# A change to a kernel

A Trainium2 kernel in Tile. Each change is traced through the code before it is run; then its result is given, and at the end why.

## The inputs

From the reference program:

~~~python
kernel_name = 'mk_adj_preln_d2_adj_1024_4aee23'
def setup_inputs(seed: int = 0):
    np.random.seed(seed)
    _w = jnp.asarray
    def _rec_inputs():
        import jax
        import jax.numpy as jnp
        _gk = jax.random.key(seed)
        x = -0.0003929 + 0.9999 * jax.random.normal(jax.random.fold_in(_gk, 1), (32, 512, 1024), jnp.float32)
        _a = jax.random.bernoulli(jax.random.fold_in(_gk, 2), 0.015625, (512, 512))
        _a = jnp.logical_or(_a, jnp.swapaxes(_a, -1, -2))
        _a = jnp.logical_or(_a, jnp.eye(512, dtype=bool))
        _af = _a.astype(jnp.float32)
        _af = _af * jax.random.uniform(jax.random.fold_in(_gk, 3), (512, 512), jnp.float32, 0.05, 0.198159)
        adj = _af
        return x, adj
    x, adj = _rec_inputs()
    def _L0_gnn_setup():
        import jax, jax.numpy as jnp
        import numpy as np
        NEG_SLOPE = 0.01
        key = jax.random.key(seed)
        k1, k2, k3, k4, k5 = jax.random.split(key, 5)
        B, C, N, O = (32, 512, 1024, 512)
        x = jax.random.normal(k1, (B, C, N), dtype=jnp.float32)
        wq = jax.random.normal(k2, (C,), dtype=jnp.float32) * (1.0 / np.sqrt(C))
        wk = jax.random.normal(k3, (C,), dtype=jnp.float32) * (1.0 / np.sqrt(C))
        wm = jax.random.normal(k4, (O, C), dtype=jnp.float32) * (1.0 / np.sqrt(C))
        bm = jax.random.normal(k5, (O,), dtype=jnp.float32) * 0.01
        return {'x': x, 'wq': wq, 'wk': wk, 'wm': wm, 'bm': bm}
    _L0_gnn_all = _L0_gnn_setup()
    _L0_gnn_in = {k: v for k, v in _L0_gnn_all.items() if k in ('wq', 'wk', 'bm', )}
    del _L0_gnn_all
    def _L1_gnn_setup():
        import jax, jax.numpy as jnp
        import numpy as np
        DIM = 199
        K_HOP = 3
        def _khop_support(n, k):
            A = np.eye(n, dtype=np.float64)
            idx = np.arange(n)
            A[idx, (idx + 1) % n] = 1.0
            A[(idx + 1) % n, idx] = 1.0
            S = np.linalg.matrix_power(A, k)
            return (S > 0).astype(np.float32)
        key = jax.random.key(seed)
        kx, kk = jax.random.split(key)
        batch, n, f = (256, DIM, 1024)
        x = jax.random.normal(kx, (batch, n, f), dtype=jnp.float32)
        support = jnp.asarray(_khop_support(n, K_HOP))
        limit = float(np.sqrt(6.0 / (n + n)))
        kernel = jax.random.uniform(kk, (n, n), minval=-limit, maxval=limit, dtype=jnp.float32)
        bias = jnp.zeros((f,), dtype=jnp.float32)
        return {'x': x, 'support': support, 'kernel': kernel, 'bias': bias}
    _L1_gnn_all = _L1_gnn_setup()
    _L1_gnn_in = {k: v for k, v in _L1_gnn_all.items() if k in ('bias', )}
    del _L1_gnn_all
    return {
        "x": x,
        "adj": adj,
        "L0_gnn_wq": _L0_gnn_in["wq"],
        "L0_gnn_wk": _L0_gnn_in["wk"],
        "L0_gnn_bm": _L0_gnn_in["bm"],
        "L1_gnn_bias": _L1_gnn_in["bias"],
    }
~~~

## The kernel

This version passes the check below.

~~~python
from contextlib import ExitStack
import concourse.bass as bass
import concourse.tile as tile
from concourse import mybir
from concourse.bass import ts
from concourse.masks import make_identity, make_lower_triangular, make_upper_triangular
from concourse._compat import with_exitstack
F32 = mybir.dt.float32
BF16 = mybir.dt.bfloat16
U32 = mybir.dt.uint32
AF = mybir.ActivationFunctionType
ALU = mybir.AluOpType
AX = mybir.AxisListType
P = 128
HALF = 512
SLOPE = 0.01
EPS = 1e-5
DATA = 126
PAIRS = 63
QUAD = 32
ROUND = 12582912.0
FAR = -1.0e30
ORDER = (4, 3, 5, 2, 6, 1, 7, 0, 8)
DONE = mybir.DependencyInfo(mybir.DependencyClass.Sync, mybir.DependencyReason.DATA)
@with_exitstack
def kernel_body(
    ctx: ExitStack,
    tc: tile.TileContext,
    x: bass.AP,
    adj: bass.AP,
    wq: bass.AP,
    wk: bass.AP,
    bm: bass.AP,
    bias: bass.AP,
    out: bass.AP,
):
    nc = tc.nc
    B, C, N = x.shape
    NC = C // P
    NN = N // P
    NH = N // HALF
    NB = N // DATA + 1
    NQ = N * QUAD // P
    W = C + 1
    HP = P // 2
    const = ctx.enter_context(tc.tile_pool(name="const", bufs=1))
    xp = ctx.enter_context(tc.tile_pool(name="xp", bufs=7))
    yp = ctx.enter_context(tc.tile_pool(name="yp", bufs=8))
    hp = ctx.enter_context(tc.tile_pool(name="hp", bufs=NC))
    vp = ctx.enter_context(tc.tile_pool(name="vp", bufs=6))
    vsp = ctx.enter_context(tc.tile_pool(name="vsp", bufs=5))
    tp = ctx.enter_context(tc.tile_pool(name="tp", bufs=3))
    gp = ctx.enter_context(tc.tile_pool(name="gp", bufs=1))
    wp = ctx.enter_context(tc.tile_pool(name="wp", bufs=1))
    sp = ctx.enter_context(tc.tile_pool(name="sp", bufs=2))
    dr = ctx.enter_context(tc.tile_pool(name="dr", bufs=1, space=bass.MemoryType.DRAM))
    ps = ctx.enter_context(tc.tile_pool(name="ps", bufs=2, space=bass.MemoryType.PSUM))
    ps_s = ctx.enter_context(tc.tile_pool(name="ps_s", bufs=1, space=bass.MemoryType.PSUM))
    adjn = gp.tile([P, NC, C], F32, tag="G", name="adjn")
    nc.sync.dma_start(adjn, adj.rearrange("(r p) c -> p r c", p=P))
    wqk = const.tile([P, NC, QUAD], F32, name="wqk")
    nc.vector.memset(wqk, 0.0)
    nc.scalar.dma_start(wqk[:, :, 0], wq.rearrange("(c p) -> p c", p=P))
    nc.scalar.dma_start(wqk[:, :, 1], wk.rearrange("(c p) -> p c", p=P))
    bm_sb = const.tile([P, NC], F32, name="bm_sb")
    nc.scalar.dma_start(bm_sb, bm.rearrange("(c p) -> p c", p=P))
    bias_sb = const.tile([P, N], F32, name="bias_sb")
    nc.scalar.dma_start(bias_sb, bias.partition_broadcast(P))
    ident = const.tile([P, P], F32, name="ident")
    make_identity(nc, ident)
    before = const.tile([P, P], F32, name="before")
    make_lower_triangular(nc, before, diag=False)
    low = vp.tile([P, P], F32, tag="v", name="low")
    make_lower_triangular(nc, low, diag=True)
    up = vp.tile([P, P], F32, tag="v", name="up")
    make_upper_triangular(nc, up, diag=False)
    mask_a = const.tile([P, HP], F32, name="mask_a")
    nc.vector.tensor_copy(mask_a[0:HP, :], before[0:HP, 0:HP])
    nc.vector.tensor_copy(mask_a[HP:P, :], low[HP:P, HP:P])
    mask_b = const.tile([P, HP], F32, name="mask_b")
    nc.vector.tensor_copy(mask_b[0:HP, :], up[0:HP, 0:HP])
    nc.vector.tensor_copy(mask_b[HP:P, :], up[HP:P, HP:P])
    nc.vector.memset(mask_b[:, 0:1], 1.0)
    ones = const.tile([P, HP], F32, name="ones")
    nc.vector.memset(ones, 1.0)
    eps_sb = const.tile([P, 1], F32, name="eps_sb")
    nc.vector.memset(eps_sb, EPS)
    nbm = const.tile([P, NC], F32, name="nbm")
    nc.vector.tensor_scalar(nbm, bm_sb, -1.0, None, ALU.mult)
    vds = [dr.tile([NB * P, W], F32, name=f"vd_{i}") for i in range(2)]
    tds = [dr.tile([NB * HP, 3 * W], F32, name=f"td_{i}") for i in range(2)]
    qds = [dr.tile([P // QUAD, NQ], F32, name=f"qd_{i}") for i in range(2)]
    pad = vp.tile([P, W], F32, tag="v", name="pad")
    nc.vector.memset(pad, 0.0)
    nc.vector.memset(pad[:, C : C + 1], FAR)
    for i in range(2):
        for h in range(NB):
            nc.sync.dma_start(vds[i][ts(h, P), :], pad)
    wmT = const.tile([P, NC, C], F32, name="wmT")
    for c in range(NC):
        pt = ps.tile([P, HALF], F32, tag="mm", name=f"pt_{c}")
        for o in range(NC):
            nc.tensor.transpose(pt[:, ts(o, P)], adjn[:, o, ts(c, P)], ident)
        nc.vector.tensor_copy(wmT[:, c, :], pt)
    wsq = const.tile([P, NC, C], F32, name="wsq")
    nc.gpsimd.tensor_tensor(wsq, adjn, adjn, ALU.mult)
    steps = []
    def at(t, f, *args):
        steps.append((t, len(steps), f, args))
    class Batch:
        pass
    def load(s, c):
        t = xp.tile([P, N], F32, tag="x", name=f"x_{s.b}_{c}")
        nc.sync.dma_start(t, x[s.b, ts(c, P), :])
        s.x[c] = t
    def reload(s, c):
        t = yp.tile([P, N], F32, tag="y", name=f"y_{s.b}_{c}")
        nc.sync.dma_start(t, x[s.b, ts(c, P), :])
        s.x[c] = t
    def shift(s, c):
        nc.gpsimd.tensor_scalar(s.x[c], s.x[c], bm_sb[:, c : c + 1], 1.0, ALU.add, ALU.mult)
    def stats(s, layer, c):
        if c == 0:
            s.mv = sp.tile([P, NC, 2], F32, tag=f"mv{layer}", name=f"mv{layer}_{s.b}")
        st = sp.tile([P, NH, 6], F32, tag=f"st{layer}", name=f"st{layer}_{s.b}_{c}")
        for i in range(NH):
            nc.vector.bn_stats(st[:, i, :], s.x[c][:, ts(i, HALF)])
        nc.vector.bn_aggr(s.mv[:, c, :], st.rearrange("p i s -> p (i s)"))
    def norm(s, layer):
        s.std = sp.tile([P, NC], F32, tag=f"std{layer}", name=f"std{layer}_{s.b}")
        nc.scalar.activation(s.std, s.mv[:, :, 1], AF.Sqrt, bias=eps_sb)
    def slopes(s, layer):
        s.rstd = sp.tile([P, NC], F32, tag=f"rstd{layer}", name=f"rstd{layer}_{s.b}")
        nc.vector.reciprocal(s.rstd, s.std)
        s.nmr = sp.tile([P, NC], F32, tag=f"nmr{layer}", name=f"nmr{layer}_{s.b}")
        nc.vector.scalar_tensor_tensor(s.nmr, s.mv[:, :, 0], -1.0, s.rstd, ALU.mult, ALU.mult)
        s.h = []
    def relu(s, layer, c):
        h = s.x[c]
        if layer == 1:
            h = hp.tile([P, N], F32, tag="h", name=f"h_{s.b}_{c}")
        nc.scalar.activation(
            h, s.x[c], AF.Relu, bias=s.nmr[:, c : c + 1], scale=s.rstd[:, c : c + 1]
        )
        s.h.append(h)
        if layer == 1:
            nc.gpsimd.tensor_tensor(s.x[c], s.x[c], bias_sb, ALU.add)
    def scores(s):
        pq = ps_s.tile([P, NQ], F32, tag="small", name=f"pq_{s.b}")
        for c in range(NC):
            for g in range(P // QUAD):
                nc.tensor.matmul(
                    pq[ts(g, QUAD), :], wqk[:, c, :], s.h[c][:, ts(g, NQ)],
                    start=(c == 0), stop=(c == NC - 1),
                )
        s.qr = wp.tile([P, NQ], F32, tag="junk", name=f"qr_{s.b}")
        nc.vector.tensor_copy(s.qr, pq)
        qd = qds[s.b % 2]
        nc.sync.dma_start(qd, s.qr[0:P:QUAD, :])
        s.qrow = wp.tile([P, N], F32, tag="qrow", name=f"qrow_{s.b}")
        nc.sync.dma_start(s.qrow, qd.rearrange("g n -> (g n)").partition_broadcast(P))
    def columns(s):
        pr = ps_s.tile([P, NQ // P, P], F32, tag="small", name=f"pr_{s.b}")
        for i in range(NQ // P):
            nc.tensor.transpose(pr[:, i, :], s.qr[:, ts(i, P)], ident)
        s.qk = sp.tile([P, 2, NN], F32, tag="qk", name=f"qk_{s.b}")
        for t in range(2):
            nc.vector.tensor_copy(
                s.qk[:, t, :].rearrange("p (g i) -> p g i", i=NQ // P),
                pr.rearrange("p i (g r) -> p g i r", r=QUAD)[:, :, :, t],
            )
    def factors(s):
        qmax = sp.tile([P, 1], F32, tag="qmax", name=f"qmax_{s.b}")
        nc.vector.tensor_reduce(qmax, s.qrow, AX.X, ALU.max)
        s.nq = sp.tile([P, 2], F32, tag="nq", name=f"nq_{s.b}")
        nc.vector.tensor_scalar(s.nq[:, 0:1], qmax, -1.0, None, ALU.mult)
        nc.vector.tensor_scalar(s.nq[:, 1:2], qmax, -SLOPE, None, ALU.mult)
        s.top = sp.tile([P, NN], F32, tag="top", name=f"top_{s.b}")
        nc.vector.tensor_scalar(s.top, s.qk[:, 1, :], qmax, 0.0, ALU.add, ALU.max)
        s.B = sp.tile([P, NN], F32, tag="B", name=f"B_{s.b}", bufs=4)
        nc.scalar.activation(s.B, s.top, AF.Exp, scale=SLOPE - 1.0)
        s.cnt = sp.tile([P, 3, NN], F32, tag="cnt", name=f"cnt_{s.b}")
        s.sgn = sp.tile([P, NN], F32, tag="sgn", name=f"sgn_{s.b}")
    def rank(s, j):
        qc = s.qk[:, 0, j : j + 1]
        junk = wp.tile([P, N], BF16, tag="junk", name=f"junk_{s.b}_{j}")
        first = 0.0
        if j:
            nc.vector.tensor_scalar(
                junk[:, 0 : j * P], s.qrow[:, 0 : j * P], qc, None, ALU.is_le, ALU.add,
                accum_out=s.cnt[:, 0, j : j + 1],
            )
            first = s.cnt[:, 0, j : j + 1]
        nc.vector.tensor_scalar(
            junk[:, j * P :], s.qrow[:, j * P :], qc, first, ALU.is_lt, ALU.add,
            accum_out=s.cnt[:, 1, j : j + 1],
        )
        nc.vector.scalar_tensor_tensor(
            junk[:, ts(j, P)], s.qrow[:, ts(j, P)], qc, before, ALU.is_equal, ALU.mult,
            accum_out=s.cnt[:, 2, j : j + 1],
        )
    def lower(s, j):
        junk = wp.tile([P, N], BF16, tag="junk2", name=f"junk2_{s.b}_{j}")
        nc.scalar.activation(
            junk, s.qrow, AF.Sign, bias=s.qk[:, 1, j : j + 1], accum_out=s.sgn[:, j : j + 1]
        )
    def pairs(rk, name, s):
        n = rk.shape[1]
        pair = sp.tile([P, n], F32, tag=f"pair{name}", name=f"pair{name}_{s.b}")
        nc.vector.tensor_scalar(pair, rk, 0.5, -0.25, ALU.mult, ALU.add)
        nc.vector.tensor_scalar(pair, pair, ROUND, -ROUND, ALU.add, ALU.add)
        block = sp.tile([P, n], F32, tag=f"block{name}", name=f"block{name}_{s.b}")
        nc.vector.tensor_scalar(
            block, pair, 1.0 / PAIRS, 0.5 / PAIRS - 0.5, ALU.mult, ALU.add
        )
        nc.vector.tensor_scalar(block, block, ROUND, -ROUND, ALU.add, ALU.add)
        return pair, block
    def to_rows(s, i):
        n = NN // 2
        j = slice(i * n, i * n + n)
        rk = sp.tile([P, n], F32, tag="rk", name=f"rk_{s.b}_{i}")
        nc.vector.tensor_tensor(rk, s.cnt[:, 1, j], s.cnt[:, 2, j], ALU.add)
        pair, block = pairs(rk, "q", s)
        nc.vector.tensor_scalar(rk, rk, float(HP), 1.0, ALU.mult, ALU.add)
        nc.vector.scalar_tensor_tensor(rk, pair, 1.0 - P, rk, ALU.mult, ALU.add)
        s.idx[i] = sp.tile([P, n], U32, tag="idx", name=f"idx_{s.b}_{i}", bufs=4)
        nc.vector.scalar_tensor_tensor(s.idx[i], block, HP + 1.0, rk, ALU.mult, ALU.add)
    def from_rows(s):
        rk = sp.tile([P, NN], F32, tag="rk2", name=f"rk2_{s.b}")
        nc.vector.tensor_scalar(rk, s.sgn, -0.5, N / 2.0, ALU.mult, ALU.add)
        nc.vector.tensor_scalar(rk, rk, ROUND, -ROUND, ALU.add, ALU.add)
        pair, block = pairs(rk, "r", s)
        s.idg = sp.tile([P, NN], U32, tag="idg", name=f"idg_{s.b}", bufs=3)
        nc.vector.scalar_tensor_tensor(s.idg, pair, 1.0, block, ALU.add, ALU.add)
        nc.vector.scalar_tensor_tensor(rk, pair, -2.0, rk, ALU.mult, ALU.add)
        s.arg = sp.tile([P, 2, NN], F32, tag="arg", name=f"arg_{s.b}", bufs=3)
        nc.vector.tensor_scalar(s.arg[:, 0, :], rk, SLOPE - 1.0, 1.0, ALU.mult, ALU.add)
        nc.vector.tensor_tensor(rk, rk, s.top, ALU.mult)
        nc.vector.tensor_scalar(rk, rk, SLOPE - 1.0, None, ALU.mult)
        nc.vector.scalar_tensor_tensor(
            s.arg[:, 1, :], s.arg[:, 0, :], s.nq[:, 0:1], rk, ALU.mult, ALU.add
        )
    def value(s, j):
        pv = ps.tile([P, HALF], F32, tag="mm", name=f"pv_{s.b}_{j}")
        for c in range(NC):
            nc.tensor.matmul(
                pv, s.h[c][:, ts(j, P)], wmT[:, c, :], start=(c == 0), stop=(c == NC - 1)
            )
        s.pv[j] = pv
    def spread(s, j):
        v = vp.tile([P, W], F32, tag="v", name=f"v_{s.b}_{j}")
        nc.scalar.copy(v[:, 0:C], s.pv.pop(j))
        s.v[j] = v
    def scatter(s, j):
        v = s.v.pop(j)
        nc.gpsimd.tensor_copy(v[:, C:W], s.qk[:, 0, j : j + 1])
        i = nc.gpsimd.indirect_dma_start(
            vds[s.b % 2][:, :],
            bass.IndirectOffsetOnAxis(ap=s.idx[j // 4][:, j % 4 : j % 4 + 1], axis=0),
            v[:, :], None,
        )
        for k in s.sc:
            tc.declare_no_dep(
                i.ins, k, query=mybir.DependencyQuery.ANY_SYNC, reason="ranks differ, so rows do"
            )
        s.sc.append(i.ins)
    def fetch(s):
        for i in range(0, NB, 3):
            t = vsp.tile([P, 3, W], F32, tag="vs", name=f"vs_{s.b}_{i}")
            for n in range(3):
                h = ORDER[i + n]
                s.vs[h] = t[:, n, :]
                d = nc.sync.dma_start(t[:, n, :], vds[s.b % 2][ts(h, P), :])
                for k in s.sc:
                    tc.add_manual_dep(d.ins, k.name, DONE, reason="any of them may hold a row")
    def keep(s):
        td = tds[s.b % 2]
        for h in range(NB):
            nc.sync.dma_start(td[ts(h, HP), 2 * W :], s.vs[h][0:HP, :])
    def weights(s):
        q = sp.tile([P, 2, NB], F32, tag="q", name=f"q_{s.b}")
        for h in range(NB):
            nc.vector.tensor_copy(q[:, 0, h : h + 1], s.vs[h][:, C:W])
            nc.vector.tensor_copy(q[:, 1, NB - 1 - h : NB - h], s.vs[h][:, C:W])
        s.w = sp.tile([P, 2, NB], F32, tag="w", name=f"w_{s.b}")
        nc.scalar.activation(s.w[:, 0, :], q[:, 0, :], AF.Exp, bias=s.nq[:, 0:1])
        nc.scalar.activation(
            s.w[:, 1, :], q[:, 1, :], AF.Exp, bias=s.nq[:, 1:2], scale=SLOPE
        )
    def later(s):
        s.e = e = sp.tile([P, 2, NB], F32, tag="e", name=f"e_{s.b}")
        nc.vector.memset(e, 0.0)
        for h in range(NB - 2, -1, -1):
            nc.vector.tensor_tensor(
                e[:, :, h : h + 1], e[:, :, h + 1 : h + 2], s.w[:, :, h + 1 : h + 2], ALU.add
            )
    def totals(s):
        pd = ps_s.tile([P, NB], F32, tag="small", name=f"pd_{s.b}")
        for k, mask in enumerate((mask_a, mask_b)):
            nc.tensor.matmul(pd[ts(k, HP), :], mask, s.w[:, k, :], start=True, stop=False)
            nc.tensor.matmul(
                pd[ts(k, HP), :], ones, s.e[:, k, :], start=False, stop=True
            )
        s.den = sp.tile([P, NB], F32, tag="den", name=f"den_{s.b}")
        nc.vector.tensor_copy(s.den, pd)
    def stationary(s, i):
        s.sm[i] = []
        for k, (mask, row) in enumerate(((mask_a, 0), (mask_b, HP))):
            m = sp.tile([P, HP], F32, tag="sm", name=f"sm_{s.b}_{i}_{k}", bufs=4)
            nc.scalar.activation(
                m, mask, AF.Identity, bias=ident[:, row : row + 1],
                scale=s.w[:, k, NB - 1 - i : NB - i],
            )
            s.sm[i].append(m)
    def scan(s, i):
        p = ps.tile([P, C], F32, tag="sc", name=f"sc_{s.b}_{i}", bufs=3)
        for k, h in enumerate((NB - 1 - i, i)):
            nc.tensor.matmul(
                p[ts(k, HP), :], s.sm[i][k], s.vs[h][:, 0:C], start=True, stop=True
            )
        s.sm.pop(i)
        s.pt[i] = p
    def sums(s, i):
        p = s.pt.pop(i)
        ha, hb = NB - 1 - i, i
        if i < NB - 1:
            nc.scalar.copy(s.vs[ha - 1][0:1, 0:C], p[0:1, :])
            nc.scalar.copy(s.vs[hb + 1][HP : HP + 1, 0:C], p[HP : HP + 1, :])
        t = tp.tile([P, W], F32, tag="t", name=f"t_{s.b}_{i}")
        nc.scalar.copy(t[:, 0:C], p)
        nc.vector.tensor_copy(t[:, C:W], s.den[:, ha : ha + 1])
        td = tds[s.b % 2]
        nc.sync.dma_start(td[ts(ha, HP), 0:W], t[0:HP, :])
        nc.sync.dma_start(td[ts(hb, HP), W : 2 * W], t[HP:P, :])
    def gather(s, j):
        if j == 0:
            s.g = gp.tile([P, NN, 3 * W], F32, tag="G", name=f"g_{s.b}")
        nc.gpsimd.indirect_dma_start(
            s.g[:, j, :], None,
            tds[s.b % 2][:, :], bass.IndirectOffsetOnAxis(ap=s.idg[:, j : j + 1], axis=0),
        )
    def excess(s):
        s.cf = sp.tile([P, 3, NN], F32, tag="cf", name=f"cf_{s.b}")
        c = s.cf[:, 2, :]
        nc.vector.tensor_tensor(c, s.g[:, :, 3 * W - 1], s.arg[:, 0, :], ALU.mult)
        nc.vector.tensor_tensor(c, c, s.arg[:, 1, :], ALU.add)
        nc.scalar.activation(c, c, AF.Exp)
    def divide(s):
        g, cf = s.g, s.cf
        den = sp.tile([P, NN], F32, tag="dn", name=f"dn_{s.b}")
        nc.vector.tensor_tensor(den, g[:, :, 2 * W - 1], s.B, ALU.mult)
        nc.vector.tensor_tensor(den, den, g[:, :, W - 1], ALU.add)
        nc.vector.tensor_tensor(den, den, cf[:, 2, :], ALU.add)
        nc.vector.reciprocal(cf[:, 0, :], den)
        nc.vector.tensor_tensor(cf[:, 1, :], cf[:, 0, :], s.B, ALU.mult)
        nc.vector.tensor_tensor(cf[:, 2, :], cf[:, 0, :], cf[:, 2, :], ALU.mult)
    def combine(s, j):
        r = s.g[:, j, 0:C]
        nc.scalar.mul(r, r, s.cf[:, 0, j : j + 1])
        for k in (1, 2):
            nc.vector.scalar_tensor_tensor(
                r, s.g[:, j, k * W : k * W + C], s.cf[:, k, j : j + 1], r, ALU.mult, ALU.add
            )
    def turn(s, i, o):
        pt = ps.tile([P, HALF], F32, tag="tr", name=f"tr_{s.b}_{i}_{o}")
        for j in range(4):
            nc.tensor.transpose(pt[:, ts(j, P)], s.g[:, 4 * i + j, ts(o, P)], ident)
        xh = s.x[o][:, ts(i, HALF)]
        nc.vector.scalar_tensor_tensor(xh, pt, nbm[:, o : o + 1], xh, ALU.max, ALU.add)
    def propagate(s, c, i):
        pg = ps.tile([P, HALF], F32, tag="mm", name=f"pg_{s.b}_{c}_{i}")
        for r in range(NC):
            nc.tensor.matmul(
                pg, wsq[:, r, ts(c, P)], s.h[r][:, ts(i, HALF)],
                start=(r == 0), stop=(r == NC - 1),
            )
        s.pg[c, i] = pg
    def finish(s, c, i):
        xh = s.x[c][:, ts(i, HALF)]
        nc.vector.tensor_tensor(xh, xh, s.pg.pop((c, i)), ALU.add)
        if i == NH - 1:
            nc.sync.dma_start(out[s.b, ts(c, P), :], s.x[c])
    T = 80.0
    for b in range(B):
        s = Batch()
        s.b, s.pv, s.v, s.sm, s.pt, s.pg = b, {}, {}, {}, {}, {}
        s.x, s.vs, s.idx, s.sc = {}, {}, {}, []
        t0 = b * T
        for c in range(NC):
            at(t0 + (-4, -3, -2, 12)[c], load, s, c)
            at(t0 + (10, 13, 16, 24)[c], stats, s, 0, c)
            at(t0 + 34 + 2.6 * c, relu, s, 0, c)
        at(t0 + 29, norm, s, 0)
        at(t0 + 33, slopes, s, 0)
        at(t0 + 46, scores, s)
        at(t0 + 49, columns, s)
        at(t0 + 64, factors, s)
        for j in range(NN):
            at(t0 + 65 + 3.5 * j, rank, s, j)
            at(t0 + 65 + 3.5 * j, lower, s, j)
            at(t0 + 54 + 4.4 * j, value, s, j)
            at(t0 + 58.5 + 4.4 * j, spread, s, j)
            at(t0 + (82 if j < 4 else 92) + 1.6 * j, scatter, s, j)
        at(t0 + 79.5, to_rows, s, 0)
        at(t0 + 93.5, to_rows, s, 1)
        at(t0 + 101, from_rows, s)
        at(t0 + 120, fetch, s)
        at(t0 + 158, weights, s)
        at(t0 + 158, keep, s)
        at(t0 + 161, later, s)
        at(t0 + 166, totals, s)
        for i in range(NB):
            at(t0 + 162 + 8 * i, stationary, s, i)
            at(t0 + 168 + 8 * i, scan, s, i)
            at(t0 + 170 + 8 * i, sums, s, i)
        for j in range(NN):
            at(t0 + 242 + 1.6 * j, gather, s, j)
        for c in range(NC):
            at(t0 + 230 + 3 * c, reload, s, c)
            at(t0 + 256 + 2 * c, shift, s, c)
        at(t0 + 280, excess, s)
        at(t0 + 283, divide, s)
        for j in range(NN):
            at(t0 + 284 + 2.5 * j, combine, s, j)
        for i in range(2):
            for o in range(NC):
                at(t0 + 295 + 10 * i + 1.5 * o, turn, s, i, o)
        for c in range(NC):
            at(t0 + 307 + 2.5 * c, stats, s, 1, c)
            at(t0 + 322 + 2.6 * c, relu, s, 1, c)
        at(t0 + 317, norm, s, 1)
        at(t0 + 321, slopes, s, 1)
        for c in range(NC):
            for i in range(NH):
                u = 2 * c + i
                at(t0 + 333 + 4.4 * u, propagate, s, c, i)
                at(t0 + 337.5 + 4.4 * u, finish, s, c, i)
    steps.sort(key=lambda e: e[:2])
    with tc.manual_schedule():
        for _, _, f, args in steps:
            f(*args)
_INS = ["x", "adj", "L0_gnn_wq", "L0_gnn_wk", "L0_gnn_bm", "L1_gnn_bias"]
def kernel(**inputs):
    import numpy as _np
    import concourse.bacc as _bacc
    import concourse.tile as _tile
    from concourse import mybir as _mybir
    from concourse.bass_utils import run_bass_kernel_spmd as _run
    nc = _bacc.Bacc("TRN2", target_bir_lowering=False, num_devices=1)
    arrays, args = {}, []
    for name in _INS:
        a = _np.ascontiguousarray(inputs[name])
        arrays[f"in_{name}_dram"] = a
        args.append(
            nc.dram_tensor(f"in_{name}_dram", a.shape, _mybir.dt.from_np(a.dtype), kind="ExternalInput").ap()
        )
    shape = inputs["x"].shape
    args.append(nc.dram_tensor("out_0_dram", shape, _mybir.dt.float32, kind="ExternalOutput").ap())
    with _tile.TileContext(nc) as tc:
        kernel_body(tc, *args)
    r = _run(nc, [arrays], core_ids=[0])
    return r.results[0]["out_0_dram"]
~~~

## The check

Each version is built for the chip and then run in the instruction-level simulator with its race detector on. The run must end, and the outputs must be finite and agree with the reference within bounds. A version can fail by a data race, a semaphore race, a deadlock, NaN or inf, wrong values, a read of memory that it has not written, or a refusal by the build. The simulator fills memory that was never written with NaN and refuses most reads of bytes that still belong to an earlier tile. Tile gives a tile its slot at its first write; tiles of one tag take their slots in the order in which the code first writes them, while other ready work may be reordered; a deadlock over slots is found when the kernel is built. The race detector takes semaphore waits and drains, with what follows from them, as order. Queue order serves between TensorE's matmuls and transposes, except in the row-tile case below; on another engine it does not order a compute instruction's write after an earlier compute instruction's read, whatever the distance. It also counts as data races, when nothing orders them, two engines on one PSUM bank and 32-partition quadrant, reads included; two matmuls from different row tiles of one tiling mode into one bank and quadrant; and two Pool instructions in which different Q7 cores both read or both write the same 16 partitions, the cores being counted from each operand's start partition. A wait on an engine's compute instruction covers its earlier compute instructions. Most reads of SBUF or PSUM bytes last written under another tensor's name are refused, padding included.

## Change 1, to the kernel above

~~~diff
--- before.py
+++ after.py
@@ -45,9 +45,9 @@
     HP = P // 2
     const = ctx.enter_context(tc.tile_pool(name="const", bufs=1))
     xp = ctx.enter_context(tc.tile_pool(name="xp", bufs=7))
-    yp = ctx.enter_context(tc.tile_pool(name="yp", bufs=8))
+    yp = ctx.enter_context(tc.tile_pool(name="yp", bufs=7))
     hp = ctx.enter_context(tc.tile_pool(name="hp", bufs=NC))
-    vp = ctx.enter_context(tc.tile_pool(name="vp", bufs=6))
+    vp = ctx.enter_context(tc.tile_pool(name="vp", bufs=8))
     vsp = ctx.enter_context(tc.tile_pool(name="vsp", bufs=5))
     tp = ctx.enter_context(tc.tile_pool(name="tp", bufs=3))
     gp = ctx.enter_context(tc.tile_pool(name="gp", bufs=1))
@@ -380,18 +380,18 @@
         nc.vector.tensor_tensor(xh, xh, s.pg.pop((c, i)), ALU.add)
         if i == NH - 1:
             nc.sync.dma_start(out[s.b, ts(c, P), :], s.x[c])
-    T = 80.0
+    T = 82.0
     for b in range(B):
         s = Batch()
         s.b, s.pv, s.v, s.sm, s.pt, s.pg = b, {}, {}, {}, {}, {}
         s.x, s.vs, s.idx, s.sc = {}, {}, {}, []
         t0 = b * T
         for c in range(NC):
-            at(t0 + (-4, -3, -2, 12)[c], load, s, c)
-            at(t0 + (10, 13, 16, 24)[c], stats, s, 0, c)
+            at(t0 + (-50, -47, -44, 10)[c], load, s, c)
+            at(t0 + (-30, -26, -22, 22)[c], stats, s, 0, c)
             at(t0 + 34 + 2.6 * c, relu, s, 0, c)
-        at(t0 + 29, norm, s, 0)
-        at(t0 + 33, slopes, s, 0)
+        at(t0 + 27, norm, s, 0)
+        at(t0 + 32, slopes, s, 0)
         at(t0 + 46, scores, s)
         at(t0 + 49, columns, s)
         at(t0 + 64, factors, s)
@@ -400,41 +400,41 @@
             at(t0 + 65 + 3.5 * j, lower, s, j)
             at(t0 + 54 + 4.4 * j, value, s, j)
             at(t0 + 58.5 + 4.4 * j, spread, s, j)
-            at(t0 + (82 if j < 4 else 92) + 1.6 * j, scatter, s, j)
+            at(t0 + (82 if j < 4 else 89) + 1.6 * j, scatter, s, j)
         at(t0 + 79.5, to_rows, s, 0)
         at(t0 + 93.5, to_rows, s, 1)
         at(t0 + 101, from_rows, s)
-        at(t0 + 120, fetch, s)
-        at(t0 + 158, weights, s)
-        at(t0 + 158, keep, s)
-        at(t0 + 161, later, s)
-        at(t0 + 166, totals, s)
+        at(t0 + 114, fetch, s)
+        at(t0 + 138, weights, s)
+        at(t0 + 138, keep, s)
+        at(t0 + 140, later, s)
+        at(t0 + 146, totals, s)
         for i in range(NB):
-            at(t0 + 162 + 8 * i, stationary, s, i)
-            at(t0 + 168 + 8 * i, scan, s, i)
-            at(t0 + 170 + 8 * i, sums, s, i)
+            at(t0 + 144 + 8.5 * i, stationary, s, i)
+            at(t0 + 150 + 8.5 * i, scan, s, i)
+            at(t0 + 152 + 8.5 * i, sums, s, i)
         for j in range(NN):
-            at(t0 + 242 + 1.6 * j, gather, s, j)
-        for c in range(NC):
-            at(t0 + 230 + 3 * c, reload, s, c)
-            at(t0 + 256 + 2 * c, shift, s, c)
-        at(t0 + 280, excess, s)
-        at(t0 + 283, divide, s)
+            at(t0 + 224 + 1.6 * j, gather, s, j)
+        for c in range(NC):
+            at(t0 + 255 + 5 * c, reload, s, c)
+            at(t0 + 267 + 3.5 * c, shift, s, c)
+        at(t0 + 258, excess, s)
+        at(t0 + 261, divide, s)
         for j in range(NN):
-            at(t0 + 284 + 2.5 * j, combine, s, j)
+            at(t0 + 262 + 2.5 * j, combine, s, j)
         for i in range(2):
             for o in range(NC):
-                at(t0 + 295 + 10 * i + 1.5 * o, turn, s, i, o)
-        for c in range(NC):
-            at(t0 + 307 + 2.5 * c, stats, s, 1, c)
-            at(t0 + 322 + 2.6 * c, relu, s, 1, c)
-        at(t0 + 317, norm, s, 1)
-        at(t0 + 321, slopes, s, 1)
+                at(t0 + 274 + 10 * i + 1.5 * o, turn, s, i, o)
+        for c in range(NC):
+            at(t0 + 287 + 2.5 * c, stats, s, 1, c)
+            at(t0 + 302 + 2.6 * c, relu, s, 1, c)
+        at(t0 + 296, norm, s, 1)
+        at(t0 + 301, slopes, s, 1)
         for c in range(NC):
             for i in range(NH):
                 u = 2 * c + i
-                at(t0 + 333 + 4.4 * u, propagate, s, c, i)
-                at(t0 + 337.5 + 4.4 * u, finish, s, c, i)
+                at(t0 + 341 + 4.4 * u, propagate, s, c, i)
+                at(t0 + 345.5 + 4.4 * u, finish, s, c, i)
     steps.sort(key=lambda e: e[:2])
     with tc.manual_schedule():
         for _, _, f, args in steps:
~~~

### Trace

1. Hunks in order.
- Pools: `yp` goes 8 to 7 bufs (tag "y"), `vp` 6 to 8 (tag "v").
- Period: `T` goes 80 to 82.
- Layer 0 head: `load` moves to -50, -47, -44, 10, `stats` to -30, -26, -22, 22, `norm` to 27, `slopes` to 32. These touch tags "x", mv0, st0, std0, rstd0, nmr0.
- `scatter` for j≥4 moves to 89+1.6j. `fetch` moves to 114 and `weights`/`keep` to 138. `later` moves to 140 and `totals` to 146 (tags v, vs, q, w, e, small; DRAM vds, tds).
- `stationary`, `scan`, `sums` become 144, 150, 152, each + 8.5i (sm, sc, t). `gather` starts at 224 (G). `reload` becomes 255+5c and `shift` 267+3.5c (y).
- `excess` 258, `divide` 261, `combine` 262+2.5j, `turn` 274, layer 1 `stats` 287, `relu` 302, `norm` 296, `slopes` 301, `propagate` 341, `finish` 345.5.
No instruction, operand or shape changes; only emission order and slot counts do.

2. Space. W = 513, so a "v" tile is 2052 B, padded to 2080. Growth is 2·2080 − 4096 = 64 B. The total looks near the limit, so in bytes:
- const: 512+32+4096+512+512+768+32+32+8192+8192 = 22880.
- xp 28672; yp 28672; hp 16384; vp 16640.
- vsp 5·6176 = 30880; tp 6240; gp 8·6156 = 49248; wp 2048+4096+2048 = 8192.
- sp: small tags with 32 B padding, plus "sm" 1024, about 4256.
The sum is 212064. The Trainium skill's SBUF page gives 224 − 16, about 208 KiB, usable. About 800 B are left, so it fits.

3. Tag "x", 7 slots. Layer 0 `relu` works in place (`h = s.x[c]`), so each tile lives until `value` j=7 at 54+30.8 = 84.8. Batch 0 loads at -50, -47, -44, 10, making 4 live. Batch 1 loads at 32, 35, 38, making 7 live, and then at 92, after 84.8. Middle batch b: its c=3 load at t0+10 follows the previous batch's release at 84.8−82 = 2.8. Every slot wait therefore points at an earlier emission.

4. Tag "y", now 7 slots: was one removed too many? Reloads are at 255, 260, 265, 270. The last accesses are the output stores in `finish` with i=1: 349.9, 358.7, 367.5, 376.3. The next batch reloads at 337 (5 live), 342 (6) and 347 (7). At 352 it needs an eighth tile, and c=0 was stored at 349.9. The following batch begins at 419. Seven suffice, by the store at 349.9 against the reload at 352.

5. Tag "v", 8 slots. `spread` at 58.5 … 89.3 fills at most eight tiles. `scatter` at 82, 83.6, 85.2, 86.8, 95.4 … 100.2 frees them, and the next spread is at 140.5. `scatter` j=4 at 95.4 reads `s.idx[1]`, built by `to_rows` at 93.5 from rank 7 at 89.5. Its order holds.

6. Tag "vs", 5 slots, three tiles a batch: (4,3,5), (2,6,1), (7,0,8). The next fetch at 196 needs a sixth tile. The first tile's last access is `scan` i=5 (h = 3, 5) at 192.5; `sums` 5 writes only vs[2] and vs[6]. So the slot is released by a matmul emitted earlier. In the version before, fetch came at 200 and scan 5 at 208: the sync queue waited while PE and ACT could go on, and sums 4 still had a t slot. The new order does not need even that.

7. PSUM. "mm" has 2 slots. `value` j=0,1,2 at 54, 58.4, 62.8 against spreads at 58.5, 62.9 leaves two live. `propagate` at 341 is phase 13, ending with `finish` at phase 48.3, before `value` at 54. The last spread is at phase 7.3, before 13. "small" has one slot, and each of pq, pr and pd is drained within its own function; `totals` is at phase 64. "sc" and "tr" are written and read 2 units apart or inside one step. The banks total 2+3+2+1 = 8, unchanged. The two engines on a bank are joined by tile dependencies, and two live tiles do not share a bank.

8. Head and scan order.
- `stats` c=3 at 22 follows load at 10; `norm` 27, `slopes` 32, `relu` 34 follow in order. mv0 is written from t0−30 and read until 32; the next is at 52 and the one after at 134, so 2 slots hold.
- `weights` 138, `later` 140, `stationary` 0 at 144, `totals` 146, `scan` 150, `sums` 152: w, e and den each exist before their reader.
- "sm", 4 slots: stationary i=2 at 161 comes after scan 0 at 150. The last scan is at 218 and the last sums at 220, before `gather` at 224.
- Could carries spoil `keep`? `keep` at 138 is emitted before the first row overwrite at 152, so its DMA reads are tracked as earlier reads.

9. Longer lives.
- nq (2 slots): 64 to 138; two batches on is 228.
- w: 138 to 212, against 302. den: to 220, against 310.
- B (4): 64 to 261, fourth following writer at 392. idg (3): 101 to 235.2; arg (3): 101 to 258; the third following writer of each is at 347.
- qrow (1): 46 to 89.5, next 128. "junk" (1): qr read at 49, ranks from 65 to 89.5, next qr at 128.
- G (1): 224 to turn at 288.5, next 306. "h" (4): 302 to propagate 371.8, next relu 384.

10. Tail values. Combines 0–3 end at 269.5, before turn i=0 at 274; combine 7 at 279.5 precedes 284. Shift c at 267, 270.5, 274, 277.5 precedes turn o at 274, 275.5, 277, 278.5, and each follows its reload. Turn i=1 at 284 … 288.5 precedes stats at 287 … 294.5, pairwise. `norm` 296, `slopes` 301 and `relu` 302 follow, then propagate and finish. No read is emitted before its write.

11. DRAM. vds[b%2] is scattered to 100.2, fetched at 114, and rewritten by b+2 at 246. `declare_no_dep` covers only scatters within one batch, whose ranks differ, and `fetch` still adds `DONE` on every entry of `s.sc`. All eight are in the list by 100.2. tds is read to 235.2, and b+2's `keep` is at 302.

12. Weighing: no race, cycle, stale read or reordered value was found, and space fits by about 800 B. The riskiest new access is the fourth reload of the next batch into the reduced "y" pool, closed by `nc.sync.dma_start(out[s.b, ts(c, P), :], s.x[c])` at 349.9 before 352. A small remaining doubt is the thin SBUF margin. The forecast is a pass.

Verdict before the run: it passes the check (chance of passing: 92 in 100).

### Result

The version passed the check. It also gave the right result on a Trainium2 chip.

## Why change 1 passed

A near version deadlocked:

~~~text
DeadlockException: Deadlock detected!
Tile y_1_3_1888 (needed by I-1889, InstDMACopy from kernel.py::118) is waiting for a slot of tag 'y' of pool 'yp' (bufs=7); all of that tag's slots are held by y_0_0_1227, y_0_1_1246, y_0_2_1267, y_0_3_1288, y_1_0_1816, y_1_1_1835, y_1_2_1861.
If the tiles on a line above must be live at the same time, raise bufs= for their tag or give some of them another tag.
  line 459, in kernel: with _tile.TileContext(nc) as tc:
~~~

From that version to this one:

~~~diff
--- before.py
+++ after.py
@@ -417,6 +417,6 @@
             at(t0 + 224 + 1.6 * j, gather, s, j)
         for c in range(NC):
-            at(t0 + 255 + 3 * c, reload, s, c)
-            at(t0 + 264 + 3 * c, shift, s, c)
+            at(t0 + 255 + 5 * c, reload, s, c)
+            at(t0 + 267 + 3.5 * c, shift, s, c)
         at(t0 + 258, excess, s)
         at(t0 + 261, divide, s)
~~~

The tightest place is tag "y", cut to `bufs=7`. Batch 0's tiles live until their output stores in `finish`, and the first of these is emitted at 345.5 + 4.4 = 349.9. Batch 1 reloads at 82 + 255 + 5c, that is 337, 342, 347 and 352. Four old tiles and three new ones are live at 347. The eighth, at 352, comes after `nc.sync.dma_start(out[s.b, ts(c, P), :], s.x[c])` for c=0, so its slot is freed by an earlier instruction.

In the near version `at(t0 + 255 + 3 * c, reload, s, c)` put batch 1's c=3 reload at 346, before 349.9. The message names exactly this: y_1_3 waits while y_0_0 to y_0_3 and y_1_0 to y_1_2 hold all seven slots. The release of y_0_0 needs its store. That store goes to the same `nc.sync` queue and is emitted after the waiting load. That this queue order closes the cycle is likely; the message names the slots only.

The deciding rule is that a slot must be freed by something that can run ahead of the tile that needs it. The slot count is in the code, and the refusal is in the message. The `shift` line follows the later reloads and still precedes each `turn`. The near version gave no program, so nothing of it reached a chip.

The trace in hindsight. Step 4 decided it: it set the reload at 352 against the store at 349.9 and counted seven live tiles at 347. These are the tag and the fourth reload that the near version's message names. It did not say that the margin is only 2.1 units, or that load and store share the sync queue. Step 2's total recounts to 212064 B, with about 800 B left, and the build that passed settles that open doubt. The slot and emission counts in steps 3 and 5 to 11 recount as written. Steps 3 to 11 take emission order as order on each queue, from `tc.manual_schedule()`, whose body is not printed.

To carry over. When a manually ordered schedule is retimed and a tag loses a slot, compare the emission time of each next-batch load with the last access of the tile whose slot it needs. Take special care where that last access is a store issued later from the same queue as the load.
